# A change to a kernel

A Trainium2 kernel in raw Bass. Each change is traced through the code before it is run; then its result is given, and at the end why.

## The inputs

From the reference program:

~~~python
kernel_name = 'mk_gps_d2_gnn_r8_4cd360'
~~~

The reference program's inputs, by name, type and shape:

~~~text
x: float32 [1250, 512]
src: int32 [41250]
dst: int32 [41250]
L0_gnn_W_self: float32 [512, 512]
L0_gnn_W_neigh: float32 [512, 512]
L0_gnn_bias: float32 [512]
L0_gnn_gamma: float32 [512]
L0_gnn_beta: float32 [512]
L0_mix_Wq: float32 [512, 512]
L0_mix_bq: float32 [512]
L0_mix_Wk: float32 [512, 512]
L0_mix_bk: float32 [512]
L0_mix_Wv: float32 [512, 512]
L0_mix_bv: float32 [512]
L0_ffn_w_gate: float32 [1408, 512]
L0_ffn_w_up: float32 [1408, 512]
L0_ffn_w_down: float32 [512, 1408]
L1_gnn_W_l: float32 [512, 512]
L1_gnn_b_l: float32 [512]
L1_gnn_W_r: float32 [512, 512]
L1_gnn_gamma: float32 [512]
L1_gnn_beta: float32 [512]
L1_mix_w_qkv: float32 [512, 1536]
L1_mix_proj_mat: float32 [8, 64, 64]
L1_mix_w_proj: float32 [512, 512]
L1_mix_b_proj: float32 [512]
L1_ffn_w_gating: float32 [512, 16]
L1_ffn_w1: float32 [16, 512, 256]
L1_ffn_w2: float32 [16, 256, 512]
~~~

## The kernel

This version passes the check below. Parts that the changes do not touch are left out, as marked.

~~~python
from contextlib import ExitStack, contextmanager
import concourse.bass as bass
from concourse import mybir
F32, F16, I32 = mybir.dt.float32, mybir.dt.float16, mybir.dt.int32
ALU, ACT, AX = mybir.AluOpType, mybir.ActivationFunctionType, mybir.AxisListType
ds = bass.ds
N, D, E = 1250, 512, 41250
TP, NT = 125, 10
KT = D // 128
CHUNKS = [(0, 418), (418, 416), (834, 416)]
H, DH = 8, 64
FFN, FT = 1408, 11
NE, HID, CAP = 16, 256, 312
CT = CAP // 3
SLOTS = NE * CAP
A_SCALE, W_SCALE = 16.0, 64.0
UNSCALE = 1.0 / (A_SCALE * W_SCALE)
EPS = 1e-5
PASSES = [(0, 0), (0, 1), (1, 0)]
EC, ER = 128, E // 128
NCH = 384
SEG = 12
RING = 6
SHARE = 4
BASE = 4096.0
HS = N // 2
HW = 314
ONE_COL = 626
Q_BANKS = [(2, 3), (0, 1)]
PER_SEG = 1 + SEG - SEG // SHARE
EXACT = 2048
class Own:
    def __init__(self, eng, sem):
        self.eng, self.sem, self.base, self.k = eng, sem, 0, 0
    def mark(self, ins):
        ins.then_inc(self.sem, 1)
        self.k += 1
        return self.base + self.k
    def after(self, mark):
        self.eng.wait_ge(self.sem, mark)
    def step(self, ins):
        self.after(self.mark(ins))
    @contextmanager
    def loop(self, count, marks):
        base = self.base + self.k
        with self.eng.Fori(0, count) as i:
            self.base, self.k = i * marks + base, 0
            yield i
            assert self.k == marks, (self.k, marks)
        self.base, self.k = base + count * marks, 0
class Banks:
    def __init__(self, full, free):
        self.full, self.free, self.before, self.uses, self.count = full, free, {}, {}, [0] * 8
    def stage(self, name, uses):
        self.before[name], self.uses[name] = list(self.count), uses
        for b, n in uses.items():
            self.count[b] += n
    def acquire(self, eng, stage, b, k):
        eng.wait_ge(self.free[b], k + (self.before[stage][b] + 1))
    def filled(self, eng, stage, b, k):
        eng.wait_ge(self.full[b], k + (self.before[stage][b] + 1))
    def emptied(self, eng, stage, b, k):
        eng.wait_ge(self.free[b], k + (self.before[stage][b] + 2))
    def after_products(self, eng, stage):
        for b, n in self.uses[stage].items():
            eng.wait_ge(self.full[b], self.before[stage][b] + n)
    def after_evacuation(self, eng, stage):
        for b, n in self.uses[stage].items():
            eng.wait_ge(self.free[b], self.before[stage][b] + n + 1)
def gps_two_layers(nc, t, out):
    ctx = ExitStack()
    with ctx:
# ... lines 73 to 75 left out
        def region(name, size):
            nonlocal top
            start[name] = top
            top += size + (-size) % 32
            assert top <= nc.sbuf_usable_end, (name, top)
        def at(name, shape, dt, where, offset=0):
            return nc.alloc_sbuf_tensor_at(name, shape, dt, offset=start[where] + offset)
# ... lines 83 to 85 left out
        X = at("X", [TP, NT, D], F32, "X")
        XN = at("XN", [TP, NT, D], F32, "XN")
        XK = at("XK", [TP, 2, NT, D], F16, "XK")
        XT = at("XT", [128, 2, KT, N], F16, "XT")
        MT = at("MT", [128, 2, KT, N], F16, "MT")
        AT = at("AT", [TP, 2, NT, N], F16, "AT")
        W = [at(f"W{s}", [128, 2, 2048], F16, "W", 8192 * s) for s in range(3)]
        STG = [at(f"STG{s}", [128, 2048], F32, "STG", 8192 * s) for s in range(2)]
        def rows(s):
            return W[s][:, :, :].rearrange("p a (k o) -> p a k o", k=KT)
        BC = at("BC", [TP, 6, D], F32, "BC")
        BQ, BV, BIAS, GAMMA, BETA, BPROJ = (BC[:, n, :] for n in range(6))
        QT = at("QT", [128, KT, N], F32, "XN")
        EK = at("EK", [TP, NT, D], F32, "AT")
        V = at("V", [TP, NT, KT, 130], F32, "AT", 20480)
        QW = at("QW", [TP, 2, 2, D], F32, "AT", 20480)
        CTX = at("CTX", [128, KT, 128], F32, "AT", 41280)
        KTOP = at("KTOP", [TP, D], F32, "AT", 43328)
        KDIAG = at("KDIAG", [128, KT, 128], F32, "AT", 45376)
        IDX = at("IDX", [128, 2, 3, EC], I32, "MT", 17408)
        IDXF = at("IDXF", [128, 2, 3, EC], F32, "MT")
        SRC, SRCV, DST, SRCB = (at(n, [128, NCH], F32, "MT", 5024 + 1536 * k) for k, n in enumerate(("SRC", "SRCV", "DST", "SRCB")))
        DREL = at("DREL", [128, 2, NCH], F16, "MT", 11168)
        I2 = at("I2", [TP, 2, 2, HW], I32, "MT")
        TMP = at("TMP", [128, 3, EC], F32, "MT", 12704)
        ONEHOT_D = at("ONEHOT_D", [128, 2, SEG, 128], F16, "MT", 14240)
        ONEHOT_S = at("ONEHOT_S", [128, RING, 2 * HW], F16, "XN")
        AWAY = at("AWAY", [128, ONE_COL], F32, "XN", 7552)
        ACC = [at(f"ACC{n}", [TP, 2, 2 * HW], F32, "XN", 10080 + 5024 * n) for n in range(2)]
        ACCI = [at(f"ACCI{n}", [TP, 2, 2 * HW], I32, "XN", 10080 + 5024 * n) for n in range(2)]
        RANGE = at("RANGE", [128, 2, 3, NT, 3], F32, "AT", 47424)
        LH = at("LH", [TP, 2, 2 * HW], I32, "W", 16384)
        DG = at("DG", [128, N], F32, "XN")
        DIAG = at("DIAG", [TP, NT, TP], F32, "XN", 5024)
        MTMP = at("MTMP", [128, 2, 3, 418], F32, "XN", 10048)
        STEPS = at("STEPS", [1, NT, 32], F32, "AT", 48160)
        HT = at("HT", [128, 2, FT, N], F16, "XN")
        GATED = at("GATED", [128, 3, 418], F32, "XN", 55008)
        WD = at("WD", [128, 2, FT, D], F16, "W")
        GU = at("GU", [128, 2, 2, 2, KT * 128], F16, "BC")
        MAG = at("MAG", [128, 3, 512], F32, "AT", 25024)
        TERN = at("TERN", [128, 3, 512], F16, "AT", 31168)
        QUANT = at("QUANT", [128, 2, 3, 512], F32, "AT", 34240)
        XN2 = at("XN2", [TP, NT, D], F32, "AT", 25024)
        G = at("G", [128, KT, N], F32, "AT")
        QP = at("QP", [128, KT, N], F32, "AT", 20000)
        PTMP = at("PTMP", [128, 3, 418], F32, "AT", 40000)
        OW = at("OW", [TP, 2, D], F32, "AT", 45024)
        QF = at("QF", [128, KT, N], F32, "XK", 320)
        KF = at("KF", [128, KT, N], F32, "MT", 352)
        KP = at("KP", [TP, NT, D], F32, "XK", 320)
        V1 = at("V1", [TP, NT, KT, 130], F32, "XN")
        PB = at("PB", [128, KT, 128], F32, "BC")
        KVB = at("KVB", [128, KT, 130], F32, "BC", 2048)
        IDNS = at("IDNS", [128, 128], F32, "BC", 4128)
        WG = at("WG", [128, KT * NE], F32, "BC", 4640)
        WGS = at("WGS", [128, 2, KT, NE], F16, "BC", 4896)
        GSTATS = at("GSTATS", [128, KT, 3, 6], F32, "BC", 5152)
        GMV = at("GMV", [128, KT, 2], F32, "BC", 5440)
        GCOL = at("GCOL", [128, 4, KT], F32, "BC", 5472)
        ZERO = at("ZERO", [128, 512], F32, "STG", 1536 * 4)
        XET = at("XET", [128, 2, 2, KT, CAP], F16, "XK")
        XE = at("XE", [CT, 2, 3, D], F32, "MT")
        HTMP = at("HTMP", [128, 2, 2 * CAP], F32, "AT")
        HH = at("HH", [128, 2, 2, 2, CAP], F16, "AT", 4992)
        EO = at("EO", [CT, 2, 3, D], F32, "AT", 9984)
        GATHER = at("GATHER", [TP, 4, D], F32, "AT", 22272)
        ROUTE = at("ROUTE", [TP, 12, NT, NE], F32, "AT", 30464)
        CARRY = at("CARRY", [TP, NT + 1, 2 * NE], F32, "AT", 38144)
        MASK = at("MASK", [TP, NT, 2, NE], F16, "AT", 39584)
        TOK = at("TOK", [TP, 12, NT], F32, "AT", 40224)
        SIDX = at("SIDX", [TP, 2, NT], I32, "AT", 40736)
        GIDX = at("GIDX", [TP, 2, NT], I32, "AT", 40832)
        EBASE = at("EBASE", [TP, 2, NE], F32, "AT", 40928)
        DUMP = at("DUMP", [TP, 2, NT], F32, "AT", 41088)
        slots_in = nc.dram_tensor("slots_in", [SLOTS + 2 * N, D], F32).ap()
        slots_out = nc.dram_tensor("slots_out", [SLOTS, D], F32).ap()
        counts_low_kept = nc.dram_tensor("counts_low_kept", [TP, NT, N], F16).ap()
        used = [0]
        def small(name, shape, dt):
            size = mybir.dt.size(dt) if hasattr(mybir.dt, "size") else {F32: 4, F16: 2, I32: 4}[dt]
            for n in shape[1:]:
                size *= n
            x = at(name, shape, dt, "C", used[0])
            used[0] += size + (-size) % 32
            assert used[0] <= 7168, name
            return x
        IDN = small("IDN", [128, 128], F32)
        ONES = small("ONES", [128, 128], F32)
        ONES16 = small("ONES16", [128, 128], F16)
        TRI16 = small("TRI16", [128, 128], F16)
        IOTA_S = small("IOTA_S", [128, ONE_COL], F16)
        IOTA_D = small("IOTA_D", [128, 128], F16)
        STATS = small("STATS", [TP, NT, 6], F32)
        MV = small("MV", [TP, NT, 2], F32)
        STD = small("STD", [TP, NT], F32)
        RSTD = small("RSTD", [TP, NT], F32)
        SM8 = small("SM8", [TP, 2, 3, H], F32)
        COL = small("COL", [128, 8, KT], F32)
        KSUM3 = small("KSUM3", [128, KT, 3], F32)
        KMX = small("KMX", [128, 3], F32)
        BK, BL, G1, B1, KMAX, KBIAS, KSUM, KREC = (COL[:, n, :] for n in range(8))
        VALUES = small("VALUES", [128, SEG], F32)
        FAR = small("FAR", [1, 2], F32)
        FARI = small("FARI", [1, 1], I32)
        DEG = small("DEG", [TP, NT], F32)
        RDEG = small("RDEG", [TP, NT], F32)
        THR = small("THR", [128, NT], F32)
        CID = small("CID", [128, 2, 3], F32)
        RED = small("RED", [128, 2, 3], F32)
        LOHI = small("LOHI", [128, 2, NT], F32)
        LOHIR = small("LOHIR", [128, 2, NT], F32)
        PLAN = small("PLAN", [1, 3, NT + 1], F32)
        MULT = small("MULT", [1, 32], F32)
        PLANI = small("PLANI", [1, 3, NT + 1], I32)
        EPSC = small("EPSC", [128, 1], F32)
        EPSA = small("EPSA", [128, 1], F32)
        EPSW = small("EPSW", [128, 1], F32)
        PS = ctx.enter_context(nc.psum_tensor("PS", [128, 8, 512], F32))
        B = [PS[:, b, :] for b in range(8)]
        def sem(name):
            return ctx.enter_context(nc.semaphore(name))
        bank_full = [sem(f"bank{b}_full") for b in range(8)]
        bank_free = [sem(f"bank{b}_free") for b in range(8)]
        bk = Banks(bank_full, bank_free)
# ... lines 211 to 229 left out
        high_split = sem("high_split")
# ... lines 231 to 252 left out
        NU = len(units)
        unit_slot = [0, 1, 2, 0, 1, 0, 1, 2, 0, 1, 2]
        last_use = {3: "mix_k", 4: "mix_q", 5: "down", 6: "down", 7: "down", 8: "gnn1", 9: "gnn1", 10: "qk1"}
        def stage_slot(n):
            return n % 2 if n < 5 else (n + 1) % 2
        def staged_count(n):
            return 16 * sum(stage_slot(m) == stage_slot(n) for m in range(min(n, NU) + 1)) if n < NU else None
        def plan(eng, T):
            lo = eng.value_load(PLANI[0:1, 0, T:T + 1], min_val=0, max_val=ER)
            n = eng.value_load(PLANI[0:1, 1, T:T + 1], min_val=1, max_val=(ER + SEG) // SEG + 1)
            before = eng.value_load(PLANI[0:1, 2, T:T + 1], min_val=0, max_val=NT * ((ER + SEG) // SEG + 1))
            return lo, n, before
# ... lines 265 to 276 left out
        slots_loaded = [sem(f"slots_loaded{n}") for n in range(2)]
# ... lines 278 to 282 left out
        def expert_staged(e, par):
            slot = (par + NU + 1) % 2
            return 16 * sum(stage_slot(m) == slot for m in range(NU)) + 32 * (e // 2 + 1)
        def stored_count(e, par):
            return 16 * (e // 2)
        def scale_use(n, a):
            stage, n = ("scale0", 0) if isinstance(n, int) and n == 0 else ("ffn_scale", n - 1)
            return (stage, 7, n) if a == 1 else (stage, 6, n * 2 + a // 2)
        block = ctx.enter_context(nc.Block())
        @block.sync
        def _(sp):
# ... lines 294 to 296 left out
            def load_weight(n):
                sl = stage_slot(n)
                sp.dma_start(STG[sl][:, :].rearrange("p (k o) -> p k o", k=KT), units[n].rearrange("(k p) o -> p k o", p=128))\
                  .then_inc(staged[sl], 16)
# ... lines 301 to 349 left out
            for n in range(7, NU):
                sp.wait_ge(weight_ready, n - 1)
                load_weight(n)
            def load_expert(e, par):
                st = STG[(par + NU + 1) % 2]
                sp.wait_ge(weight_ready, e + (NU - 1))
                sp.dma_start(st[:, 0:1024].rearrange("p (k h) -> p k h", k=KT), t["L1_ffn_w1"][ds(e, 1), :, :].rearrange("a (k p) h -> p (a k) h", p=128))\
                  .then_inc(staged[(par + NU + 1) % 2], 16)
                sp.dma_start(st[:, 1024:2048].rearrange("p (k d) -> p k d", k=2), t["L1_ffn_w2"][ds(e, 1), :, :].rearrange("a (k p) d -> p (a k) d", p=128))\
                  .then_inc(staged[(par + NU + 1) % 2], 16)
            def load_slots(e, par):
                if not isinstance(e, int):
                    bk.filled(sp, "slots_T", 2, e - 2)
                sp.dma_start(XE[:, par, :, :], slots_in[ds(e * CAP, CAP), :].rearrange("(c p) d -> p c d", p=CT)).then_inc(slots_loaded[par], 16)
            def store_slots(e, par):
                bk.emptied(sp, "expert", 7, e)
                sp.dma_start(slots_out[ds(e * CAP, CAP), :].rearrange("(c p) d -> p c d", p=CT), EO[:, par, :, :]).then_inc(outs_stored[par], 16)
            for par in range(2):
                load_expert(par, par)
            sp.wait_ge(scattered, 16 * 2 * NT)
            for par in range(2):
                load_slots(par, par)
            with sp.Fori(0, NE // 2 - 1) as i:
                for par in range(2):
                    load_expert(i * 2 + (par + 2), par)
                    load_slots(i * 2 + (par + 2), par)
                    store_slots(i * 2 + par, par)
            for par in range(2):
                store_slots(NE - 2 + par, par)
            for i in range(NT):
                sp.wait_ge(y_ready, i + 1)
                sp.dma_start(out[i * TP:(i + 1) * TP, :], X[:, i, :]).then_inc(stored, 16)
            sp.wait_ge(stored, 16 * NT)
        @block.gpsimd
        def _(pool):
# ... lines 385 to 406 left out
            def prescale(n):
                st = STG[stage_slot(n)]
                pool.wait_ge(staged[stage_slot(n)], staged_count(n))
                g.tensor_scalar(st[:, :], st[:, :], W_SCALE, 1.0, ALU.mult, ALU.mult).then_inc(prescaled, 1)
            def split_low(n):
                prescale(n)
                pool.wait_ge(high_split, n + 1)
                w = W[unit_slot[n]]
                g.tensor_tensor(w[:, 1, :], STG[stage_slot(n)][:, :], w[:, 0, :], ALU.subtract)\
                 .then_inc(weight_ready, 1)
            def keep_low(done, XN):
                with pool.Fori(0, NT) as i:
                    pool.wait_ge(xk_high, i + (done + 1))
                    g.tensor_tensor(XK[:, 1, ds(i, 1), :], XN[:, ds(i, 1), :], XK[:, 0, ds(i, 1), :], ALU.subtract).then_inc(xk_low, 1)
            split_low(0)
            keep_low(0, XN)
# ... lines 423 to 452 left out
            def quantise(n, par):
                pool.wait_ge(ternary, n + 1)
                g.tensor_tensor(QUANT[:, par, :, :], TERN[:, :, :], QUANT[:, par, :, :], ALU.mult)\
                 .then_inc(quantised, 1)
            def quantised_low(n, par):
                pool.wait_ge(ffn_high, n * 2 + 2)
                own.mark(g.tensor_tensor(GU[:, par, :, 1, :], QUANT[:, par, 0:2, :], GU[:, par, :, 0, :], ALU.subtract))
                g.tensor_tensor(WD[:, 1, ds(n, 1), :], QUANT[:, par, 2:3, :], WD[:, 0, ds(n, 1), :], ALU.subtract).then_inc(ffn_low, 1)
            quantise(0, 0)
            quantise(1, 1)
# ... lines 463 to 480 left out
            for n in range(5, NU):
                split_low(n)
            bk.after_products(pool, "proj")
            g.iota(EBASE[:, 0, :], [[CAP, NE]], base=0, channel_multiplier=0, allow_small_or_imprecise_dtypes=True).then_inc(route_consts, 1)
            g.iota(EBASE[:, 1, :], [[-1, NE]], base=NE, channel_multiplier=0, allow_small_or_imprecise_dtypes=True).then_inc(route_consts, 1)
            g.iota(DUMP[:, :, :], [[1, 2], [2 * TP, NT]], base=SLOTS, channel_multiplier=2, allow_small_or_imprecise_dtypes=True).then_inc(route_consts, 1)
            def expert_low(e, par):
                pool.wait_ge(high_split, e + (NU + 1))
                g.tensor_tensor(W[par][:, 1, :], STG[(par + NU + 1) % 2][:, :], W[par][:, 0, :], ALU.subtract)\
                 .then_inc(weight_ready, 1)
            expert_low(0, 0)
            expert_low(1, 1)
            pool.wait_ge(places_ready, 2)
            pool.wait_ge(zero_stored, 16)
            for i in range(NT):
                for c in range(2):
                    g.indirect_dma_start(out=slots_in, out_offset=bass.IndirectOffsetOnAxis(ap=SIDX[:, c, i:i + 1], axis=0),
                                         in_=XN[:, i, :], in_offset=None).then_inc(scattered, 16)
            with pool.Fori(0, NE // 2 - 1) as i:
                for u in range(2):
                    expert_low(i * 2 + (u + 2), u)
            for u in range(2):
                pool.wait_ge(outs_stored[u], 16 * (NE // 2))
            for n in range(2 * NT):
                if n >= 4:
                    pool.wait_ge(half_added if n % 2 == 0 else y_ready, (n - 4) // 2 + 1)
                g.indirect_dma_start(out=GATHER[:, n % 4, :], out_offset=None, in_=slots_out,
                                     in_offset=bass.IndirectOffsetOnAxis(ap=GIDX[:, n % 2, n // 2:n // 2 + 1], axis=0))\
                 .then_inc(gathered[n % 4], 16)
        @block.scalar
        def _(act):
            s = nc.scalar
            own = Own(act, act_own)
            def split_high(n):
                act.wait_ge(prescaled, n + 1)
                if n in last_use:
                    bk.after_products(act, last_use[n])
                s.activation(W[unit_slot[n]][:, 0, :], STG[stage_slot(n)][:, :], ACT.Copy).then_inc(high_split, 1)
            def std_of(n, half, ready):
                rows = slice(half * NT // 2, (half + 1) * NT // 2)
                s.activation(STD[:, rows], MV[:, rows, 1], ACT.Sqrt, bias=EPSA[:TP, :], scale=A_SCALE ** -2).then_inc(ready, 1)
            def keep_high(n, XN=XN):
                with act.Fori(0, NT // 2) as i:
                    act.wait_ge(xn_ready, i + n)
                    s.activation(XK[:, 0, ds(i + (n - 1) % NT, 1), :], XN[:, ds(i + (n - 1) % NT, 1), :], ACT.Copy).then_inc(xk_high, 1)
            def transposed_high(stage):
                with act.Fori(0, 2) as i:
                    for u in range(NT // 2):
                        bk.filled(act, stage, u, i)
                        s.activation(XT[:, 0, :, ds(i * (N // 2) + u * TP, TP)],
                                     B[u][:, 0:KT * TP].rearrange("p (k n) -> p k n", k=KT), ACT.Copy).then_inc(xt_high, 1)
            def stds(n):
                for half in range(2):
                    act.wait_ge(var_ready, 2 * n + half + 1)
                    std_of(n, half, std_ready)
# ... lines 536 to 545 left out
            with act.Fori(0, NT // 2) as i:
                for u in range(2):
                    act.wait_ge(k_seen, i * 2 + (u + 2))
                    s.activation(EK[:, ds(i * 2 + u, 1), :], B[6 + u][:TP, :].unsqueeze(1), ACT.Copy, scale=UNSCALE).then_inc(bank_free[6 + u], 1)
            act.wait_ge(edges_loaded, 97)
            s.activation(IDXF[:, :, :, :], IDX[:, :, :, :], ACT.Copy).then_inc(edges_float, 1)
            bk.filled(act, "mix_kbias", 7, 0)
            s.activation(KTOP[:, :], B[7][:TP, :], ACT.Copy).then_inc(kbias_ready, 1)
            act.wait_ge(kbias_ready, 1)
            act.sem_inc(bank_free[7], 1)
            bk.after_evacuation(act, "mix_k")
            def q_exps(i):
                for u in range(2):
                    act.wait_ge(q_shifted, i * 2 + (u + 1))
                    s.activation(QW[:, i % 2, u, :], QW[:, i % 2, u, :], ACT.Exp).then_inc(q_exp, 1)
# ... lines 561 to 576 left out
            def counts_high_part(T):
                for b in range(3):
                    n = min(4, NT - 4 * b)
                    bk.filled(act, "counts_T", b, T)
                    s.activation(AT[:, 0, 4 * b:4 * b + n, T * TP:(T + 1) * TP], B[b][:TP, 0:n * TP].rearrange("p (s d) -> p s d", s=n),
                                 ACT.Copy).then_inc(counts_high, 1)
            def as_integers(f):
                act.wait_ge(onehot_free, f * SEG + RING)
                act.wait_ge(lohi_ready, f + 1)
                s.activation(I2[:, ds((f + 1) % 2, 1), :, :].rearrange("p a h c -> p (a h) c"),
                             PS[:TP, ds((f + 1) % 2 * 2 + 4, 2), 0:HW], ACT.Copy).then_inc(seg_int, 1)
            act.wait_ge(plan_ready, 1)
            act.sem_inc(act_onehot_ready, 1)
# ... lines 590 to 610 left out
            def means_high(stage):
                with act.Fori(0, KT // 2) as i:
                    for u in range(2):
                        for c, (lo, n) in enumerate(CHUNKS):
                            bk.emptied(act, stage, 3 * u + c, i)
                            s.activation(MT[:, 0, ds(i * 2 + u, 1), lo:lo + n], MTMP[:, u, c:c + 1, 0:n], ACT.Copy)\
                             .then_inc(mean_high, 1)
            means_high("agg0")
            def magnitudes(n, par):
                if not (isinstance(n, int) and n == 0):
                    act.wait_ge(ternary, n)
                act.wait_ge(ffn_staged[par], (n // 2) * 48 + 48 if isinstance(n, int) else n)
                s.activation(MAG[:, :, :].rearrange("p a c -> p (a c)"), STG[(par + 1) % 2][:, 0:1536], ACT.Abs).then_inc(magnitude, 1)
            def scale_rows(n, par):
                for a in range(3):
                    b = (6, 7, 6)[a]
                    bk.filled(act, *scale_use(n, a))
                    if a == 0 and not (isinstance(n, int) and n < 2):
                        act.wait_ge(ffn_low, n - 1)
                    s.activation(QUANT[:, par, a, :], B[b][:, :], ACT.Identity, bias=EPSW[:, :], scale=W_SCALE / 128)\
                     .then_inc(bank_free[b], 1)
            def quantised_high(n, par):
                act.wait_ge(quantised, n + 1)
                s.activation(GU[:, par, :, 0, :], QUANT[:, par, 0:2, :], ACT.Copy).then_inc(ffn_high, 1)
                s.activation(WD[:, 0, ds(n, 1), :], QUANT[:, par, 2:3, :], ACT.Copy).then_inc(ffn_high, 1)
            def gates(j):
                for c, (lo, n) in enumerate(CHUNKS):
                    bk.filled(act, "ffn", c, j)
                    if not (isinstance(j, int) and j == 0):
                        act.wait_ge(hidden_done, j * 3 + (c + 1 - 3))
                    s.activation(GATED[:, c, 0:n], B[c][:, 0:n], ACT.Silu, scale=UNSCALE).then_inc(bank_free[c], 1)
                for c, (lo, n) in enumerate(CHUNKS):
                    bk.emptied(act, "ffn", 3 + c, j)
                    s.activation(HT[:, 0, ds(j, 1), lo:lo + n], GATED[:, c:c + 1, 0:n], ACT.Copy).then_inc(hidden_high, 1)
            act.wait_ge(counts_spilled, 16)
            bk.after_products(act, "agg0")
# ... lines 647 to 649 left out
            act.wait_ge(quantised, 1)
            s.activation(GU[:, 0, :, 0, :], QUANT[:, 0, 0:2, :], ACT.Copy).then_inc(ffn_high, 1)
            for half in range(2):
                act.wait_ge(gnn_var, half + 1)
# ... lines 654 to 656 left out
            bk.after_products(act, "gnn0")
            s.activation(WD[:, 0, 0:1, :], QUANT[:, 0, 2:3, :], ACT.Copy).then_inc(ffn_high, 1)
            scale_rows(1, 1)
            transposed_high("ln1_T")
# ... lines 661 to 703 left out
            def parts_T(stage, banks):
                with act.Fori(0, NT // 2) as i:
                    for u in range(2):
                        bk.filled(act, stage, banks[u], i)
                        s.activation(XT[:, 0, :, ds(i * (2 * TP) + u * TP, TP)],
                                     B[banks[u]][:, 0:KT * TP].rearrange("p (k n) -> p k n", k=KT), ACT.Copy,
                                     scale=A_SCALE).then_inc(xt_high, 1)
            parts_T("att_T", (6, 7))
            act.wait_ge(route_loaded, 16)
            s.activation(WGS[:, 0, :, :].rearrange("p k e -> p (k e)"), WG[:, :], ACT.Copy, scale=W_SCALE).then_inc(wg_high, 1)
            def expert_high(e, par):
                act.wait_ge(expert_prescaled, e + 1)
                if isinstance(e, int) and e < 2:
                    bk.after_products(act, "v1")
                else:
                    for b in (5, 6, 7):
                        bk.filled(act, "expert", b, e - 2)
                s.activation(W[par][:, 0, :], STG[(par + NU + 1) % 2][:, :], ACT.Copy).then_inc(high_split, 1)
            expert_high(0, 0)
            expert_high(1, 1)
            stds(3)
            transposed_high("ln3_T")
            act.wait_ge(gate_exp_in, 1)
            s.activation(ROUTE[:, 0, :, :], ROUTE[:, 0, :, :], ACT.Exp).then_inc(gate_exp, 1)
            def slots_high_parts(e, par):
                for b in range(3):
                    bk.filled(act, "slots_T", b, e)
                    s.activation(XET[:, par, 0, :, b * CT:(b + 1) * CT], B[b][:, 0:KT * CT].rearrange("p (k n) -> p k n", k=KT),
                                 ACT.Copy).then_inc(slots_high, 1)
            def relus(e, par):
                for m in range(2):
                    bk.filled(act, "hidden", 3 + m, e)
                    s.activation(HTMP[:, par, m * CAP:(m + 1) * CAP], B[3 + m][:, 0:CAP], ACT.Relu, scale=UNSCALE * A_SCALE)\
                     .then_inc(bank_free[3 + m], 1)
                for m in range(2):
                    bk.emptied(act, "hidden", 3 + m, e)
                s.activation(HH[:, par, 0, :, :].rearrange("p m c -> p (m c)"), HTMP[:, par, :], ACT.Copy).then_inc(relu_high, 1)
            def first_out(e, par):
                bk.filled(act, "expert", 5, e)
                if not (isinstance(e, int) and e < 2):
                    act.wait_ge(outs_stored[par], stored_count(e, par))
                s.activation(EO[:, par, 0, :], B[5][:CT, :], ACT.Copy, scale=UNSCALE).then_inc(bank_free[5], 1)
            slots_high_parts(0, 0)
            for e in range(NE):
                relus(e, e % 2)
                if e + 1 < NE:
                    slots_high_parts(e + 1, (e + 1) % 2)
                first_out(e, e % 2)
                if e + 2 < NE:
                    expert_high(e + 2, e % 2)
        @block.tensor
        def _(pe):
            te = nc.tensor
            for b in range(8):
                pe.sem_inc(bank_free[b], 1)
            pe.wait_ge(consts_made, 12)
            def sum_products(dst, pairs):
                for n, (a, b) in enumerate(pairs):
                    last = te.matmul(dst, a, b, start=(n == 0), stop=(n == len(pairs) - 1))
                return last
            def normed_T(stage, done, XN=XN):
                for i in range(NT):
                    pe.wait_ge(xn_ready, done + i + 1)
                    b = i % (NT // 2)
                    bk.acquire(pe, stage, b, i // (NT // 2))
                    for k in range(KT):
                        last = te.transpose(B[b][:, k * TP:(k + 1) * TP], XN[:, i, k * 128:(k + 1) * 128],
                                            IDN[:TP, :TP])
                    last.then_inc(bank_full[b], 1)
            def by_token(stage, banks, terms, weights_done=0):
                with pe.Fori(0, NT // 2) as i:
                    for u in range(2):
                        bk.acquire(pe, stage, banks[u], i)
                        sum_products(B[banks[u]][:TP, :], [
                            (a[:, pa, k, ds(i * (2 * TP) + u * TP, TP)], w[:, pw, k, :])
                            for a, w, kt in terms for k in range(kt) for pa, pw in PASSES
                        ]).then_inc(bank_full[banks[u]], 1)
            def by_feature(stage, banks, m, terms, use):
                for c, (lo, n) in enumerate(CHUNKS):
                    bk.acquire(pe, stage, banks[c], use)
                    sum_products(B[banks[c]][:, 0:n], [
                        (w[:, pw, k, m * 128:(m + 1) * 128], a[:, pa, k, lo:lo + n])
                        for a, w in terms for k in range(KT) for pw, pa in PASSES
                    ]).then_inc(bank_full[banks[c]], 1)
# ... lines 788 to 805 left out
            def q_pair(i):
                for u in range(2):
                    b = Q_BANKS[i % 2][u]
                    bk.acquire(pe, "mix_q", b, i // 2)
                    sum_products(B[b][:TP, :], [
                        (XT[:, pa, k, (2 * i + u) * TP:(2 * i + u + 1) * TP], rows(1)[:, pw, k, :])
                        for k in range(KT) for pa, pw in PASSES
                    ]).then_inc(bank_full[b], 1)
# ... lines 814 to 843 left out
            def counts_transposes(T):
                pe.wait_ge(deg_ready, T + 1)
                for b in range(3):
                    bk.acquire(pe, "counts_T", b, T)
                    for j in range(min(4, NT - 4 * b)):
                        sb = 4 * b + j
                        last = te.transpose(B[b][:TP, j * TP:(j + 1) * TP], ACC[T % 2][:, sb // 5, sb % 5 * TP:(sb % 5 + 1) * TP],
                                            IDN[:TP, :TP])
                    last.then_inc(bank_full[b], 1)
# ... lines 853 to 873 left out
            def degrees(stage, done):
                pe.wait_ge(diag_ready, done + 1)
                for b, (lo, n) in enumerate(CHUNKS):
                    bk.acquire(pe, stage, b, 0)
                    te.matmul(B[b][:, 0:n], ONES[:TP, :], DIAG[:, :, :].rearrange("p a b -> p (a b)")[:, lo:lo + n], start=True,
                              stop=True).then_inc(bank_full[b], 1)
# ... lines 880 to 886 left out
                            def products(pa, pb, first, last):
                                for sb in range(NT):
                                    ins = te.matmul(B[3 * u + c][:, 0:n], XK[:, pa, sb, ds(i * 256 + 128 * u, 128)], AT[:, pb, sb, lo:lo + n],
                                                    start=first and sb == 0, stop=last and sb == NT - 1, skip_group_check=True)
                                return ins
# ... lines 892 to 902 left out
            def scale_sum(n, a):
                b = (6, 7, 6)[a]
                pe.wait_ge(magnitude, n + 1)
                bk.acquire(pe, *scale_use(n, a))
                te.matmul(B[b][:, :], ONES[:, :], MAG[:, a, :], start=True, stop=True).then_inc(bank_full[b], 1)
# ... lines 908 to 977 left out
            def att_transposes(i):
                pe.wait_ge(att_ready, i + 1)
                bk.acquire(pe, "att_T", 6 + i % 2, i // 2)
                for k in range(KT):
                    last = te.transpose(B[6 + i % 2][:, k * TP:(k + 1) * TP], OW[:, i % 2, k * 128:(k + 1) * 128], IDN[:TP, :TP])
                last.then_inc(bank_full[6 + i % 2], 1)
# ... lines 984 to 991 left out
            att_transposes(NT - 1)
            pe.wait_ge(weight_ready, NU)
            pe.wait_ge(gnn1_done, KT)
            bk.after_evacuation(pe, "att_T")
# ... lines 996 to 1016 left out
            for b, lhs in ((5, TRI16), (6, ONES16)):
                bk.acquire(pe, "places", b, 0)
                te.matmul(B[b][:TP, 0:NT * 2 * NE], lhs[:TP, :TP], MASK[:, :, :, :].rearrange("p t c e -> p (t c e)"), start=True, stop=True)\
                  .then_inc(bank_full[b], 1)
            def slots_transposes(e, par):
                pe.wait_ge(slots_loaded[par], (e // 2 + 1) * 16)
                for b in range(3):
                    bk.acquire(pe, "slots_T", b, e)
                    for k in range(KT):
                        last = te.transpose(B[b][:, k * CT:(k + 1) * CT], XE[:, par, b, k * 128:(k + 1) * 128], IDN[:CT, :CT])
                    last.then_inc(bank_full[b], 1)
            def hidden(e, par):
                pe.wait_ge(weight_ready, e + (NU + 1))
                for b in range(3):
                    bk.emptied(pe, "slots_T", b, e)
                w1 = W[par][:, :, 0:1024].rearrange("p a (k h) -> p a k h", k=KT)
                for m in range(2):
                    bk.acquire(pe, "hidden", 3 + m, e)
                    sum_products(B[3 + m][:, 0:CAP], [
                        (w1[:, pw, k, m * 128:(m + 1) * 128], XET[:, par, pa, k, :]) for k in range(KT) for pw, pa in PASSES
                    ]).then_inc(bank_full[3 + m], 1)
            def expert_out(e, par):
                pe.wait_ge(relu_low, e + 1)
                w2 = W[par][:, :, 1024:2048].rearrange("p a (k d) -> p a k d", k=2)
                for c in range(3):
                    bk.acquire(pe, "expert", 5 + c, e)
                    sum_products(B[5 + c][:CT, :], [
                        (HH[:, par, pa, k, c * CT:(c + 1) * CT], w2[:, pw, k, :]) for k in range(2) for pa, pw in PASSES
                    ]).then_inc(bank_full[5 + c], 1)
            slots_transposes(0, 0)
            for e in range(NE):
                hidden(e, e % 2)
                if e + 1 < NE:
                    slots_transposes(e + 1, (e + 1) % 2)
                expert_out(e, e % 2)
        @block.vector
        def _(dve):
            v = nc.vector
            own = Own(dve, dve_own)
            def heads(x):
                return x.rearrange("p (h d) -> p h d", h=H)
            def stats(i, x):
                return v.bn_stats(STATS[:, i, :], x[:, i, :])
            def mean_var(half, ready):
                for i in range(half * NT // 2, (half + 1) * NT // 2):
                    last = v.bn_aggr(MV[:, i, :], STATS[:, i, :])
                    if i % (NT // 2) < NT // 2 - 1:
                        m = own.mark(last)
                last.then_inc(ready, 1)
                own.after(m)
            def norm(stage, n, evacuate=None, XN=XN):
                for half in range(2):
# ... lines 1069 to 1084 left out
                    with dve.Fori(0, NT // 2) as i:
                        tile = ds(i + tiles[0], 1)
                        v.tensor_scalar(XN[:, tile, :], X[:, tile, :], MV[:, tile, 0:1].rearrange("p a b -> p (a b)"), RSTD[:, tile],
                                        ALU.subtract, ALU.mult).then_inc(xn_ready, 1)
                transposed_low(stage, n)
            def transposed_low(stage, n):
                with dve.Fori(0, 2) as i:
                    for u in range(NT // 2):
                        dve.wait_ge(xt_high, i * (NT // 2) + (NT * (n + (n == 3)) + u + 1))
                        cols = ds(i * (N // 2) + u * TP, TP)
                        v.scalar_tensor_tensor(XT[:, 1, :, cols], B[u][:, 0:KT * TP].rearrange("p (k n) -> p k n", k=KT),
                                               1.0, XT[:, 0, :, cols], ALU.mult, ALU.subtract).then_inc(bank_free[u], 1)
            def add_products(stage, b0):
                def evacuate(i):
                    b = b0 + i % 2
                    bk.filled(dve, stage, b, i // 2)
                    v.scalar_tensor_tensor(X[:, i, :], B[b][:TP, :], UNSCALE, X[:, i, :], ALU.mult, ALU.add).then_inc(bank_free[b], 1)
                    return lambda: bk.emptied(dve, stage, b, i // 2)
                return evacuate
# ... lines 1104 to 1129 left out
            def q_shift(i):
# ... lines 1131 to 1141 left out
                for u in range(2):
                    v.tensor_tensor(heads(qw[:, u, :]), heads(qw[:, u, :]), SM8[:, u, 0, :].unsqueeze(2).to_broadcast([TP, H, DH]),
                                    ALU.subtract).then_inc(q_shifted, 1)
            q_shift(0)
            for i in range(NT // 2):
# ... lines 1147 to 1165 left out
            def per_tile(x):
                return x.unsqueeze(1).to_broadcast([128, NT, 3])
# ... lines 1168 to 1211 left out
            def unpack(f):
                dve.wait_ge(seg_int, f + 2)
                dve.wait_ge(acc_added, f + 1)
                both = I2[:, ds((f + 1) % 2, 1), :, :].rearrange("p a h c -> p (a h c)")
                v.tensor_scalar(LH[:, 0, :], both, int(BASE) - 1, None, ALU.bitwise_and).then_inc(dve_free, 1)
                v.tensor_scalar(LH[:, 1, :], both, 12, None, ALU.logical_shift_right).then_inc(lohi_ready, 1)
            def counts_low(T):
                for b in range(3):
                    n = min(4, NT - 4 * b)
                    dve.wait_ge(counts_high, 3 * T + b + 1)
                    cols = slice(T * TP, (T + 1) * TP)
                    v.scalar_tensor_tensor(AT[:, 1, 4 * b:4 * b + n, cols], B[b][:TP, 0:n * TP].rearrange("p (s d) -> p s d", s=n),
                                           1.0, AT[:, 0, 4 * b:4 * b + n, cols], ALU.mult, ALU.subtract).then_inc(bank_free[b], 1)
# ... lines 1225 to 1272 left out
            def ternaries(n, par):
                w = STG[(par + 1) % 2][:, 0:1536].rearrange("p (a c) -> p a c", a=3)
                for a in (2, 1):
                    bk.emptied(dve, *scale_use(n, a))
                if not (isinstance(n, int) and n == 0):
                    dve.wait_ge(quantised, n)
                own.mark(v.scalar_tensor_tensor(MAG[:, :, :], QUANT[:, par, :, :], 0.5 / W_SCALE, w, ALU.mult, ALU.is_lt))
                own.step(v.scalar_tensor_tensor(TERN[:, :, :], QUANT[:, par, :, :], -0.5 / W_SCALE, w, ALU.mult, ALU.is_gt))
                v.tensor_tensor(TERN[:, :, :], MAG[:, :, :], TERN[:, :, :], ALU.subtract).then_inc(ternary, 1)
# ... lines 1282 to 1313 left out
            def hiddens(j):
                for c, (lo, n) in enumerate(CHUNKS):
                    bk.filled(dve, "ffn", 3 + c, j)
                    bk.emptied(dve, "ffn", c, j)
                    v.scalar_tensor_tensor(GATED[:, c, 0:n], B[3 + c][:, 0:n], UNSCALE * A_SCALE, GATED[:, c, 0:n], ALU.mult, ALU.mult)\
                     .then_inc(bank_free[3 + c], 1)
                for c, (lo, n) in enumerate(CHUNKS):
                    dve.wait_ge(hidden_high, j * 3 + (c + 1))
                    v.tensor_tensor(HT[:, 1, ds(j, 1), lo:lo + n], GATED[:, c:c + 1, 0:n], HT[:, 0, ds(j, 1), lo:lo + n], ALU.subtract)\
                     .then_inc(hidden_done, 1)
# ... lines 1324 to 1389 left out
            def expert_prescale(e, par):
                st = STG[(par + NU + 1) % 2]
                dve.wait_ge(staged[(par + NU + 1) % 2], expert_staged(e, par))
                v.tensor_scalar(st[:, :], st[:, :], W_SCALE, None, ALU.mult).then_inc(expert_prescaled, 1)
            def att_low(i):
                b, cols = 6 + i % 2, slice(i * TP, (i + 1) * TP)
                dve.wait_ge(xt_high, 3 * NT + i + 1)
                v.scalar_tensor_tensor(XT[:, 1, :, cols], B[b][:, 0:KT * TP].rearrange("p (k n) -> p k n", k=KT), A_SCALE,
                                       XT[:, 0, :, cols], ALU.mult, ALU.subtract).then_inc(bank_free[b], 1)
# ... lines 1399 to 1417 left out
            v.scalar_tensor_tensor(WGS[:, 1, :, :].rearrange("p k e -> p (k e)"), WG[:, :], W_SCALE, WGS[:, 0, :, :].rearrange("p k e -> p (k e)"),
                                   ALU.mult, ALU.subtract).then_inc(wg_ready, 1)
            dve.wait_ge(bproj_added, NT)
            norm("ln3_T", 3, add_products("proj", 0))
            R = [ROUTE[:, n, :, :] for n in range(12)]
            K = [TOK[:, n, :] for n in range(12)]
            def by_expert(x):
                return x.unsqueeze(2).to_broadcast([TP, NT, NE])
            def by_tokens(x):
                return x.unsqueeze(1).to_broadcast([TP, NT, NE])
# ... lines 1428 to 1430 left out
            own.step(v.tensor_reduce(K[0], R[0], AX.X, ALU.max))
            v.tensor_tensor(R[0], R[0], by_expert(K[0]), ALU.subtract).then_inc(gate_exp_in, 1)
            dve.wait_ge(gate_exp, 1)
            own.step(v.tensor_reduce(K[0], R[0], AX.X, ALU.add))
# ... lines 1435 to 1470 left out
            for c in range(2):
# ... lines 1472 to 1484 left out
                dve.wait_ge(places_ready, c + 1)
            def slots_low(e, par):
                for b in range(3):
                    dve.wait_ge(slots_high, e * 3 + (b + 1))
                    cols = slice(b * CT, (b + 1) * CT)
                    v.scalar_tensor_tensor(XET[:, par, 1, :, cols], B[b][:, 0:KT * CT].rearrange("p (k n) -> p k n", k=KT), 1.0,
                                           XET[:, par, 0, :, cols], ALU.mult, ALU.subtract).then_inc(bank_free[b], 1)
            def relu_lows(e, par):
                dve.wait_ge(relu_high, e + 1)
                v.tensor_tensor(HH[:, par, 1, :, :].rearrange("p m c -> p (m c)"), HTMP[:, par, :], HH[:, par, 0, :, :].rearrange("p m c -> p (m c)"),
                                ALU.subtract).then_inc(relu_low, 1)
            def outs(e, par):
                if not (isinstance(e, int) and e < 2):
                    dve.wait_ge(outs_stored[par], stored_count(e, par))
                for c in (1, 2):
                    bk.filled(dve, "expert", 5 + c, e)
                    if c == 2:
                        bk.emptied(dve, "expert", 5, e)
                    v.tensor_scalar(EO[:, par, c, :], B[5 + c][:CT, :], UNSCALE, None, ALU.mult).then_inc(bank_free[5 + c], 1)
            slots_low(0, 0)
            for e in range(NE):
                relu_lows(e, e % 2)
                if e + 1 < NE:
                    slots_low(e + 1, (e + 1) % 2)
                if e + 2 < NE:
                    expert_prescale(e + 2, e % 2)
                outs(e, e % 2)
            for i in range(NT):
                for c in range(2):
                    n = 2 * i + c
                    dve.wait_ge(gathered[n % 4], 16 * (n // 4 + 1))
                    if c:
                        dve.wait_ge(half_added, i + 1)
                    v.scalar_tensor_tensor(X[:, i, :], GATHER[:, n % 4, :], K[2 + c][:, i:i + 1], X[:, i, :], ALU.mult, ALU.add)\
                     .then_inc(y_ready if c else half_added, 1)
def arrange(inputs):
    import numpy as np
# ... lines 1522 to 1532 left out
def kernel(**inputs):
    import concourse.bacc as bacc
    from concourse import mybir as mb
    from concourse.bass_utils import run_bass_kernel_spmd
    nc = bacc.Bacc("TRN2", target_bir_lowering=False, num_devices=1)
    arrays = {f"in_{k}_dram": a for k, a in arrange(inputs).items()}
    t = {k[3:-5]: nc.dram_tensor(k, a.shape, mb.dt.from_np(a.dtype), kind="ExternalInput").ap() for k, a in arrays.items()}
    out = nc.dram_tensor("out_dram", (N, D), F32, kind="ExternalOutput").ap()
    gps_two_layers(nc, t, out)
    return run_bass_kernel_spmd(nc, [arrays], core_ids=[0]).results[0]["out_dram"]
~~~

## The check

Each version is built for the chip and then run in the instruction-level simulator with its race detector on. The run must end, and the outputs must be finite and agree with the reference within bounds. A version can fail by a data race, a semaphore race, a deadlock, NaN or inf, wrong values, a read of memory that it has not written, or a refusal by the build. The simulator fills memory that was never written with NaN and refuses most reads of bytes that still belong to an earlier tile.

## Change 1, to the kernel above

~~~diff
--- before.py
+++ after.py
@@ -364,18 +364,22 @@
             def store_slots(e, par):
                 bk.emptied(sp, "expert", 7, e)
                 sp.dma_start(slots_out[ds(e * CAP, CAP), :].rearrange("(c p) d -> p c d", p=CT), EO[:, par, :, :]).then_inc(outs_stored[par], 16)
-            for par in range(2):
-                load_expert(par, par)
+            for e in range(3):
+                load_expert(e, e % 2)
             sp.wait_ge(scattered, 16 * 2 * NT)
             for par in range(2):
                 load_slots(par, par)
-            with sp.Fori(0, NE // 2 - 1) as i:
+            with sp.Fori(0, NE // 2 - 2) as i:
                 for par in range(2):
-                    load_expert(i * 2 + (par + 2), par)
+                    load_expert(i * 2 + (par + 3), 1 - par)
                     load_slots(i * 2 + (par + 2), par)
                     store_slots(i * 2 + par, par)
-            for par in range(2):
-                store_slots(NE - 2 + par, par)
+            load_expert(NE - 1, 1)
+            for e in range(NE - 4, NE):
+                if e + 2 < NE:
+                    bk.filled(sp, "slots_T", 2, e)
+                    sp.dma_start(XE[:, e % 2, :, :], slots_in[(e + 2) * CAP:(e + 3) * CAP, :].rearrange("(c p) d -> p c d", p=CT)).then_inc(slots_loaded[e % 2], 16)
+                store_slots(e, e % 2)
             for i in range(NT):
                 sp.wait_ge(y_ready, i + 1)
                 sp.dma_start(out[i * TP:(i + 1) * TP, :], X[:, i, :]).then_inc(stored, 16)
@@ -484,21 +488,20 @@
             g.iota(EBASE[:, 0, :], [[CAP, NE]], base=0, channel_multiplier=0, allow_small_or_imprecise_dtypes=True).then_inc(route_consts, 1)
             g.iota(EBASE[:, 1, :], [[-1, NE]], base=NE, channel_multiplier=0, allow_small_or_imprecise_dtypes=True).then_inc(route_consts, 1)
             g.iota(DUMP[:, :, :], [[1, 2], [2 * TP, NT]], base=SLOTS, channel_multiplier=2, allow_small_or_imprecise_dtypes=True).then_inc(route_consts, 1)
-            def expert_low(e, par):
+            def expert_low(e):
                 pool.wait_ge(high_split, e + (NU + 1))
-                g.tensor_tensor(W[par][:, 1, :], STG[(par + NU + 1) % 2][:, :], W[par][:, 0, :], ALU.subtract)\
+                g.tensor_tensor(W[e % 3][:, 1, :], STG[(e + NU + 1) % 2][:, :], W[e % 3][:, 0, :], ALU.subtract)\
                  .then_inc(weight_ready, 1)
-            expert_low(0, 0)
-            expert_low(1, 1)
+            expert_low(0)
+            expert_low(1)
             pool.wait_ge(places_ready, 2)
             pool.wait_ge(zero_stored, 16)
             for i in range(NT):
                 for c in range(2):
                     g.indirect_dma_start(out=slots_in, out_offset=bass.IndirectOffsetOnAxis(ap=SIDX[:, c, i:i + 1], axis=0),
                                          in_=XN[:, i, :], in_offset=None).then_inc(scattered, 16)
-            with pool.Fori(0, NE // 2 - 1) as i:
-                for u in range(2):
-                    expert_low(i * 2 + (u + 2), u)
+            for e in range(2, NE):
+                expert_low(e)
             for u in range(2):
                 pool.wait_ge(outs_stored[u], 16 * (NE // 2))
             for n in range(2 * NT):
@@ -711,20 +714,20 @@
             parts_T("att_T", (6, 7))
             act.wait_ge(route_loaded, 16)
             s.activation(WGS[:, 0, :, :].rearrange("p k e -> p (k e)"), WG[:, :], ACT.Copy, scale=W_SCALE).then_inc(wg_high, 1)
-            def expert_high(e, par):
+            def expert_high(e):
                 act.wait_ge(expert_prescaled, e + 1)
-                if isinstance(e, int) and e < 2:
-                    bk.after_products(act, "v1")
+                if e < 3:
+                    bk.after_products(act, "v1" if e < 2 else "proj")
                 else:
-                    for b in (5, 6, 7):
-                        bk.filled(act, "expert", b, e - 2)
-                s.activation(W[par][:, 0, :], STG[(par + NU + 1) % 2][:, :], ACT.Copy).then_inc(high_split, 1)
-            expert_high(0, 0)
-            expert_high(1, 1)
+                    bk.filled(act, "expert", 7, e - 3)
+                s.activation(W[e % 3][:, 0, :], STG[(e + NU + 1) % 2][:, :], ACT.Copy).then_inc(high_split, 1)
+            expert_high(0)
+            expert_high(1)
             stds(3)
             transposed_high("ln3_T")
             act.wait_ge(gate_exp_in, 1)
             s.activation(ROUTE[:, 0, :, :], ROUTE[:, 0, :, :], ACT.Exp).then_inc(gate_exp, 1)
+            expert_high(2)
             def slots_high_parts(e, par):
                 for b in range(3):
                     bk.filled(act, "slots_T", b, e)
@@ -744,13 +747,16 @@
                     act.wait_ge(outs_stored[par], stored_count(e, par))
                 s.activation(EO[:, par, 0, :], B[5][:CT, :], ACT.Copy, scale=UNSCALE).then_inc(bank_free[5], 1)
             slots_high_parts(0, 0)
+            relus(0, 0)
+            slots_high_parts(1, 1)
             for e in range(NE):
-                relus(e, e % 2)
                 if e + 1 < NE:
-                    slots_high_parts(e + 1, (e + 1) % 2)
+                    relus(e + 1, (e + 1) % 2)
+                if e + 2 < NE:
+                    slots_high_parts(e + 2, e % 2)
                 first_out(e, e % 2)
-                if e + 2 < NE:
-                    expert_high(e + 2, e % 2)
+                if e + 3 < NE:
+                    expert_high(e + 3)
         @block.tensor
         def _(pe):
             te = nc.tensor
@@ -1029,7 +1035,7 @@
                 pe.wait_ge(weight_ready, e + (NU + 1))
                 for b in range(3):
                     bk.emptied(pe, "slots_T", b, e)
-                w1 = W[par][:, :, 0:1024].rearrange("p a (k h) -> p a k h", k=KT)
+                w1 = W[e % 3][:, :, 0:1024].rearrange("p a (k h) -> p a k h", k=KT)
                 for m in range(2):
                     bk.acquire(pe, "hidden", 3 + m, e)
                     sum_products(B[3 + m][:, 0:CAP], [
@@ -1037,17 +1043,20 @@
                     ]).then_inc(bank_full[3 + m], 1)
             def expert_out(e, par):
                 pe.wait_ge(relu_low, e + 1)
-                w2 = W[par][:, :, 1024:2048].rearrange("p a (k d) -> p a k d", k=2)
+                w2 = W[e % 3][:, :, 1024:2048].rearrange("p a (k d) -> p a k d", k=2)
                 for c in range(3):
                     bk.acquire(pe, "expert", 5 + c, e)
                     sum_products(B[5 + c][:CT, :], [
                         (HH[:, par, pa, k, c * CT:(c + 1) * CT], w2[:, pw, k, :]) for k in range(2) for pa, pw in PASSES
                     ]).then_inc(bank_full[5 + c], 1)
             slots_transposes(0, 0)
+            hidden(0, 0)
+            slots_transposes(1, 1)
             for e in range(NE):
-                hidden(e, e % 2)
                 if e + 1 < NE:
-                    slots_transposes(e + 1, (e + 1) % 2)
+                    hidden(e + 1, (e + 1) % 2)
+                if e + 2 < NE:
+                    slots_transposes(e + 2, e % 2)
                 expert_out(e, e % 2)
         @block.vector
         def _(dve):
@@ -1501,14 +1510,18 @@
                     if c == 2:
                         bk.emptied(dve, "expert", 5, e)
                     v.tensor_scalar(EO[:, par, c, :], B[5 + c][:CT, :], UNSCALE, None, ALU.mult).then_inc(bank_free[5 + c], 1)
+            expert_prescale(2, 0)
             slots_low(0, 0)
+            relu_lows(0, 0)
+            slots_low(1, 1)
             for e in range(NE):
-                relu_lows(e, e % 2)
                 if e + 1 < NE:
-                    slots_low(e + 1, (e + 1) % 2)
+                    relu_lows(e + 1, (e + 1) % 2)
                 if e + 2 < NE:
-                    expert_prescale(e + 2, e % 2)
+                    slots_low(e + 2, e % 2)
                 outs(e, e % 2)
+                if e + 3 < NE:
+                    expert_prescale(e + 3, (e + 1) % 2)
             for i in range(NT):
                 for c in range(2):
                     n = 2 * i + c
~~~

### Trace

**Step 1. Hunks in order.**
- SP: `load_expert` runs for experts 0, 1, 2 before the `scattered` wait. The loop has 6 trips, loads 2i+3 (STG1) and 2i+4 (STG0). The tail loads expert 15, does slots 14 and 15 and stores 12 to 15. Touched: STG, XE, `staged`, `slots_loaded`, `outs_stored`.
- Pool: `expert_low(e)` uses W[e % 3], unrolled.
- ACT: `expert_high(e)` uses W[e % 3]. Expert 2 waits for "proj", and from expert 3 on only for bank 7 of expert e-3. relus and slots_high_parts run one expert ahead.
- PE: w1 and w2 come from W[e % 3]. hidden runs one ahead of expert_out and slots_transposes two ahead.
- DVE: prescale(2) comes first. relu_lows and slots_low run one ahead, and prescale(e+3) follows outs(e).

**Step 2. Does the new SP sequence cover every expert?** The trips of `Fori(0, 6)` give:
- i=0: load experts 3 and 4, slots 2 and 3, stores 0 and 1.
- i=3: load experts 9 and 10, slots 8 and 9, stores 6 and 7.
- i=5: load experts 13 and 14, slots 12 and 13, stores 10 and 11.
- Tail: expert 15, then slots 14, store 12, slots 15, store 13, stores 14 and 15.

Each is done once. The par arguments 1 and 0 match the parities of 2i+3 and 2i+4. The slot is (par+12)%2 = par.

**Step 3. Is STG overwritten early?** `sp.wait_ge(weight_ready, e + (NU - 1))` with NU = 11 gives 12 for expert 2. That is 11 units plus `expert_low(0)`, the last reader of STG0. Expert 3 waits for 13 (low(1), STG1), expert 9 for 19 (low(7)) and expert 15 for 25 (low(13)). low(e) itself waits for `high_split` e+12, so the ACT read of STG is also finished. ZERO lies in STG0 at byte 6144, but the load of expert 0 already covered those bytes before the change, so loading expert 2 adds no new overlap.

**Step 4. The `staged` counts.** For expert 2, `expert_staged(2, 0)` asks for the slot-0 units plus 64, that is both DMAs of experts 0 and 2. The second pair is issued only after low(0), which follows prescale(0), so no early increments can fill the wait for expert 0. `expert_prescale(e + 3, (e + 1) % 2)` has the parity of e+3. After prescale(2), the loop gives 3 at e=0, 8 at e=5 and 15 at e=12, so the order of `expert_prescaled` is kept.

**Step 5. Is W[2] free for expert 2?** `unit_slot` puts unit 10 in slot 2, and `last_use[10]` is "qk1", so the earlier tenant, unit 7, is done by then. The uses of units are in lines left out. The slots point to unit 10 being the proj weights, with slots 0 and 1 free after "v1". `expert_high(2)` waits for "proj" products, the last dense stage with weights. LH and WD also overlay W. LH belongs to the count building and WD to layer 0's FFN, and both come before unit 10. The region holds 3 × 8192 bytes, so slot 2 exists.

**Step 6. Is one bank enough for reuse from expert 3 on?** `bk.filled(act, "expert", 7, e - 3)`: expert 3 writes W[0], read by hidden(0) and expert_out(0). expert_out runs banks 5, 6, 7 in program order, and hidden(0) is earlier still. The Trainium skill (TensorE: Matmul & The Clock Gate) states that matmuls start and complete in program order, so the increment on bank 7's last matmul covers the banks 5 and 6 matmuls. Expert 15 waits for expert 12, also W[0]. The Pool write to W[e % 3][:, 1] follows through `high_split`. hidden(e) waits for `weight_ready` e+12, which is exactly low(e). expert_out(e) reads the same slot: expert e+3, the next tenant, cannot enter before it is done.

**Step 7. XET and XE, both of depth two.** slots_high_parts(2) writes XET[0], read by hidden(0). It waits for full of slots_T(2), issued by PE after hidden(1), so hidden(0) has completed. At e=7, slots 9 write XET[1] after hidden(8), with hidden(7) done. DVE slots_low follows `slots_high`. XE: load_slots(e) waits for bank 2 of slots_T(e-2). The tail's `bk.filled(sp, "slots_T", 2, e)` at e=12 guards slots 14 the same way, and `slots_in[14*CAP:15*CAP]` has the right 312 rows.

**Step 8. HTMP and HH with relus one ahead.** relus(2) writes HTMP[0] and HH[0]. Their readers are the Copy in relus(0), which relu_lows(0) waits for by `relu_high`, relu_lows(0) itself and expert_out(0). relus(2) waits for full[3] of hidden(2). PE order is hidden(1), slots_T(2), expert_out(0), hidden(2). expert_out(0) waited for `relu_low` 1, so relu_lows(0) has finished too. The last case, relus(15), follows hidden(15), after expert_out(13). This holds on every schedule.

**Step 9. PSUM banks and EO.** Hidden uses banks 3 and 4, expert 5 to 7, slots_T 0 to 2, so reordering between stages crosses no bank. acquire(hidden, 3, e+1) needs relus(e)'s release. acquire(slots_T, b, e+2) needs slots_low(e+1), issued on DVE before outs(e). Each bank's counts still rise once per expert. EO[par] is written after `outs_stored[par]` reaches 16·(e//2), and the store waits for bank 7's release. Before that release DVE has waited for bank 5 (ACT's part), so all three parts are ordered as before.

**Step 10. Can start-up deadlock?** ACT blocks at expert_high(2) on `expert_prescaled` 3. DVE reaches prescale(2) after `places_ready`. Between the Exp and slots_high_parts ACT formerly issued nothing, so DVE's unseen routing lines needed no ACT work there. prescale(2) needs expert 2 staged, which SP issues after low(0) and ahead of `scattered`. Pool does low(0) before its scatters. The chain is open-ended.

**Step 11. Steady state.**
- e=0: PE hidden(1) needs low(1) and slots_low(1). slots_T(2) needs load_slots(2), which follows only load 3 (low(1)). expert_out(0) then runs. ACT relus(1), slots_high(2), first_out(0); DVE relu_lows(1), slots_low(2), outs(0), prescale(3); ACT high(3). SP store(0) follows outs(0).
- e=1: hidden(2) needs low(2). slots_T(3) needs store(0), load 4 (low(2)) and load_slots(3), all reachable. outs(1) then permits prescale(4), staged already.
- e=2: hidden(3) needs low(3), whose high(3) ran at the end of e=0. slots_T(4) needs store(1) and load 5 (low(3)).
- e=12: slots_T(14) needs store(11), load 15 (low(13), from high(13) after first_out(10)) and slots_T(12). expert_out(12) is behind it but none of those need it.
- e=15: only expert_out(15) remains. `outs_stored` reaches 128 on each parity.

No cycle appears.

**Step 12. Legality and names.** Pool's tensor_tensor touches only SBUF. `e` is a Python integer wherever `% 3` is taken (ACT, Pool, PE), and the SP loop's register values are used only in ds and in waits. `par` for `EO`, `HH` and `XET` is unchanged.

**Step 13. Weighing.** No fault was found. The riskiest new access is ACT's overwrite of W[e % 3] after a wait on bank 7 alone. It is closed by `bk.filled(act, "expert", 7, e - 3)` with PE's in-order completion. Next is W[2] for expert 2, closed by the "proj" wait, with the unit list unseen. The forecast is that the version builds, runs to the end and matches the reference.

Verdict before the run: it passes the check (chance of passing: 91 in 100).

### Result

The version passed the check.

## Why change 1 passed

A near version deadlocked:

~~~text
DeadlockException: Deadlock detected!
simulate(): machine quiescent with 18 timeline(s) still parked — deadlock:
  core 0 I-10463: parked on SemWait { wait: SyncWait { sync_type: semaphore, id: 203, ant_name: Some("slots_loaded0"), wait_mode: sem_ge_imm, wait_value: Some(16), wait_reg: None }, receive_overhead_ns: 12 }
  core 0 I-1222: parked on SemWait { wait: SyncWait { sync_type: semaphore, id: 122, ant_name: Some("high_split"), wait_mode: sem_ge_imm, wait_value: Some(14), wait_reg: None }, receive_overhead_ns: 35 }
[cut]
~~~

From that version to this one:

~~~diff
--- before.py
+++ after.py
@@ -365,16 +365,20 @@
                 bk.emptied(sp, "expert", 7, e)
                 sp.dma_start(slots_out[ds(e * CAP, CAP), :].rearrange("(c p) d -> p c d", p=CT), EO[:, par, :, :]).then_inc(outs_stored[par], 16)
-            for par in range(2):
-                load_expert(par, par)
+            for e in range(3):
+                load_expert(e, e % 2)
             sp.wait_ge(scattered, 16 * 2 * NT)
             for par in range(2):
                 load_slots(par, par)
-            with sp.Fori(0, NE // 2 - 1) as i:
+            with sp.Fori(0, NE // 2 - 2) as i:
                 for par in range(2):
-                    load_expert(i * 2 + (par + 2), par)
+                    load_expert(i * 2 + (par + 3), 1 - par)
                     load_slots(i * 2 + (par + 2), par)
                     store_slots(i * 2 + par, par)
-            for par in range(2):
-                store_slots(NE - 2 + par, par)
+            load_expert(NE - 1, 1)
+            for e in range(NE - 4, NE):
+                if e + 2 < NE:
+                    bk.filled(sp, "slots_T", 2, e)
+                    sp.dma_start(XE[:, e % 2, :, :], slots_in[(e + 2) * CAP:(e + 3) * CAP, :].rearrange("(c p) d -> p c d", p=CT)).then_inc(slots_loaded[e % 2], 16)
+                store_slots(e, e % 2)
             for i in range(NT):
                 sp.wait_ge(y_ready, i + 1)
@@ -489,6 +493,6 @@
                 g.tensor_tensor(W[e % 3][:, 1, :], STG[(e + NU + 1) % 2][:, :], W[e % 3][:, 0, :], ALU.subtract)\
                  .then_inc(weight_ready, 1)
-            for e in range(3):
-                expert_low(e)
+            expert_low(0)
+            expert_low(1)
             pool.wait_ge(places_ready, 2)
             pool.wait_ge(zero_stored, 16)
@@ -497,5 +501,5 @@
                     g.indirect_dma_start(out=slots_in, out_offset=bass.IndirectOffsetOnAxis(ap=SIDX[:, c, i:i + 1], axis=0),
                                          in_=XN[:, i, :], in_offset=None).then_inc(scattered, 16)
-            for e in range(3, NE):
+            for e in range(2, NE):
                 expert_low(e)
             for u in range(2):
~~~

The place that could most easily have broken is the start of expert 2, where two in-order queues meet the scatters.

In the near version SP loads only experts 0 and 1 before `sp.wait_ge(scattered, 16 * 2 * NT)`, which is 320. Pool runs `for e in range(3): expert_low(e)` before the 20 scatters that raise it. `expert_low(2)` waits for `high_split` 2 + 12 = 14, the value in the message for I-1222. That increment is `expert_high(2)`, which needs `expert_prescaled` 3. `expert_prescale(2, 0)` needs expert 2 staged, and that load stood behind the `scattered` wait. The cycle is closed. `slots_loaded0` at 16 is likely PE's `slots_transposes(0, 0)`, a bystander, since `load_slots(0, 0)` sits behind the same SP wait.

This version cuts the cycle twice. `for e in range(3): load_expert(e, e % 2)` stages expert 2 first; its own wait is `weight_ready` 12, met by `expert_low(0)`, which precedes the scatters. Pool now runs only `expert_low(0)` and `expert_low(1)` ahead of them. By the printed code either cut alone would break this cycle; not run. The rule, a wait blocks everything behind it on its queue, comes from the code and the message.

Weight reuse holds by `bk.filled(act, "expert", 7, e - 3)` and the skill's in-order matmul completion.

The trace in hindsight. The forecast was right. Step 10 decided it: it followed low(0), the load of expert 2 and the scatters, which is the chain the near version closed into a cycle. Step 6 closed the weight reuse.
Step 1, "only for bank 7 of expert e-3": `act.wait_ge(expert_prescaled, e + 1)` also stands there for every expert.
Step 11, "follows only load 3 (low(1))": `load_slots(2)` also waits on full of bank 2 for slots_T(0), and stands behind `scattered` and two slot loads. The conclusion survives.
Step 5 guessed unit 10's role and the proj use from left-out lines, and step 10 leaned on unseen DVE routing lines. The pass shows no fault there in the simulator; it settles nothing about the chip.

To carry over. When a prefetch is deepened across in-order queues that also share a one-off barrier, follow the first extra item through every queue, and check that no stage ahead of the barrier's increments needs a load queued behind the barrier's wait.
